# A change to a kernel

A Trainium2 kernel in raw Bass. Each change is traced through the code before it is run; then its result is given, and at the end why.

## The inputs

From the reference program:

~~~python
kernel_name = 'mk_dlrm_tower_d1_rec_r8_ea4f64'
~~~

The reference program's inputs, by name, type and shape:

~~~text
dense_ctx: float32 [1024, 16]
ids: int32 [1024, 32]
tbl_0: float32 [1000, 16]
tbl_1: float32 [12500, 16]
tbl_2: float32 [125000, 16]
tbl_3: float32 [12500, 16]
tbl_4: float32 [125000, 16]
tbl_5: float32 [1250, 16]
tbl_6: float32 [1000, 16]
tbl_7: float32 [1000, 16]
tbl_8: float32 [1250, 16]
tbl_9: float32 [125000, 16]
tbl_10: float32 [1000, 16]
tbl_11: float32 [12500, 16]
tbl_12: float32 [125000, 16]
tbl_13: float32 [125000, 16]
tbl_14: float32 [1000, 16]
tbl_15: float32 [1250, 16]
tbl_16: float32 [125000, 16]
tbl_17: float32 [12500, 16]
tbl_18: float32 [125000, 16]
tbl_19: float32 [12500, 16]
tbl_20: float32 [1000, 16]
tbl_21: float32 [12500, 16]
tbl_22: float32 [125000, 16]
tbl_23: float32 [125000, 16]
tbl_24: float32 [125000, 16]
tbl_25: float32 [1000, 16]
tbl_26: float32 [125000, 16]
tbl_27: float32 [1000, 16]
tbl_28: float32 [1250, 16]
tbl_29: float32 [1000, 16]
tbl_30: float32 [125000, 16]
tbl_31: float32 [12500, 16]
W_top1: float32 [208, 512]
b_top1: float32 [512]
W_top2: float32 [512, 256]
b_top2: float32 [256]
W_top3: float32 [256, 1]
L0_rec_W0: float32 [32, 32, 64]
L0_rec_W1: float32 [32, 64, 64]
L0_rec_W2: float32 [32, 64, 64]
~~~

## The kernel

This version passes the check below. Lines that stand in the diff are not repeated here, as marked.

~~~python
from contextlib import ExitStack
import concourse.bass as bass
from concourse import mybir
F32 = mybir.dt.float32
I32 = mybir.dt.int32
U32 = mybir.dt.uint32
ALU = mybir.AluOpType
RELU = mybir.ActivationFunctionType.Relu
SQUARE = mybir.ActivationFunctionType.Square
AX_X = mybir.AxisListType.X
B, M, D = 1024, 32, 16
K = 64
Q = 4
CHUNK = 512
PAIR = 2 * CHUNK
NP = B * D // PAIR
BP = PAIR // D
BC = CHUNK // D
GPP = BP // Q
T = M // Q
ST = 4
XT = 2
QB = 2
RING = 4
POOL_RING = 2
# ... lines 26 to 31 stand in the diff
for _p in range(2, NP):
    SLOTS += [(1, _p), (2, _p - 1)]
SLOTS += [(2, NP - 1)]
NS = len(SLOTS)
SLOT_OF = {s: i for i, s in enumerate(SLOTS)}
def v0_units(i):
    return 3 if i >= POOL_FROM else 4
# ... lines 39 to 56 stand in the diff
            return ctx.enter_context(nc.sbuf_tensor(name, shape, dt))
        def pb(name, shape):
            return ctx.enter_context(nc.psum_tensor(name, shape, F32))
        def sem(name):
            return ctx.enter_context(nc.semaphore(name))
        x0_dram = nc.dram_tensor("x0_scratch", [NP, 2 * M, PAIR], F32).ap()
        ids_sb = sb("ids_sb", [128, NP * GPP], I32)
        lim_sb = sb("lim_sb", [128, 2])
        rows_sb = sb("rows_sb", [128, NP * GPP], U32)
        gath = [sb(f"gath{i}", [128, GPP, D]) for i in range(2)]
# ... lines 67 to 82 stand in the diff
        wt3_sb = sb("wt3_sb", [128, F2 // 128])
        state = [sb(f"state{l}", [128, CHUNK]) for l in range(3)]
        z_sb = [sb(f"z{l}_sb", [128, NP, BC]) for l in range(3)]
# ... lines 86 to 91 stand in the diff
        wt2_sb = m_rep[:, spare + 2, :].rearrange("p (c f) -> p c f", f=F2)
        wt1a = m_rep[:, spare + 3, 0:F1]
        wt1b = m_rep[0:K + NCTX, spare + 3, F1:2 * F1]
        h1 = prod[:, 0:2, :, :].rearrange("p a b c -> p (a b) c")
        h2 = prod[:, 2, :, :]
        y_sb = prod[0:1, 3, 0, :]
        rep = [pb(f"rep{v}", [128, PAIR]) for v in range(2)]
        acc1 = pb("acc1", [128, CHUNK])
        acc2 = pb("acc2", [128, CHUNK])
        pair_sum = pb("pair_sum", [128, PAIR])
        acc0 = pair_sum[:, 0:CHUNK]
        acc_of = [acc0, acc1, acc2]
# ... lines 104 to 109 stand in the diff
        rows_ready = sem("rows_ready")
# ... lines 111 to 128 stand in the diff
        xb_ready = sem("xb_ready")
        unit_ready = sem("unit_ready")
        unit_used = sem("unit_used")
        pool_ready = sem("pool_ready")
        pool_used = sem("pool_used")
        state_ready = [sem(f"state_ready{l}") for l in range(3)]
        z_ready = [sem(f"z_ready{l}") for l in range(3)]
        z_in = [sem(f"z_in{i}") for i in range(2)]
        top_ready = sem("top_ready")
        top_read = sem("top_read")
        y_ready = sem("y_ready")
        out_done = sem("out_done")
        def after(eng, s, count):
            if count > 0:
                eng.wait_ge(s, count)
        def m_tiles(p, t, n):
            first = p % M_BUFS * T + t
            return m_rep[:, first:first + n, :]
# ... lines 147 to 156 stand in the diff
                eng.wait_ge(pool_ready, POOL_AT[("u", i)] + 1)
        block = ctx.enter_context(nc.Block())
        @block.sync
        def _(sp):
# ... lines 161 to 185 stand in the diff
                    for q in range(Q):
                        m = T * q + 2 * j
                        rows = x0_dram[p, m:m + 1, :]
                        src = bass.AP(rows.tensor, rows.offset, [[0, M], [1, 2 * PAIR]])
                        dst = m_tiles(p, 2 * j, 2)[M * q:M * q + M]
                        sp.dma_start(dst, src).then_inc(m_in[p % M_BUFS][j], 16)
            slot_read(sp, SLOT_OF[(2, NP - 3)])
            for src, dst in ((wt1[0:2 * K, :], wt1a), (wt1[2 * K:3 * K + NCTX, :], wt1b), (wt2, wt2_sb), (wt3, wt3_sb[:, :]),
                             (bt1, b1_sb[:, :]), (bt2, b2_sb[:, :]), (dense, z2c[K:K + NCTX, :])):
                sp.dma_start(dst, src).then_inc(top_in, 16)
            for half in range(2):
                ps = slice(NP // 2 * half, NP // 2 * half + NP // 2)
                for l, dst in ((0, z01[0:K, :]), (1, z01[K:2 * K, :]), (2, z2c[0:K, :])):
                    sp.wait_ge(z_ready[l], ps.stop)
                    v = dst.rearrange("k (p a b) -> k p a b", a=2, b=BC)
                    for a in range(2):
                        sp.dma_start(v[:, ps, a, :], z_sb[l][K * a:K * a + K, ps, :]).then_inc(z_in[half], 16)
            sp.wait_ge(y_ready, Q)
            sp.dma_start(out.rearrange("b one -> one b"), y_sb).then_inc(out_done, 16)
            sp.wait_ge(out_done, 16)
        @block.gpsimd
        def _(pool):
            def gather(first, count):
# ... lines 209 to 219 stand in the diff
                else:
                    pool.wait_ge(pool_used, at - POOL_RING + 1)
# ... lines 222 to 228 stand in the diff
                m_loaded(pool, p, T // 2 - 1)
                pool.wait_ge(xb_ready, i - POOL_FROM + 1)
                product(POOL_AT[("u", i)], m_tiles(p, T - 2, 2), xb[i % 2])
            pool.wait_ge(rows_ready, 1)
# ... lines 233 to 243 stand in the diff
            for i in range(POOL_FROM, NS):
                l, p = SLOTS[i]
                if l == 1:
                    unit(i)
                    gather(ahead, 4)
                    if p + 1 < NP:
                        layer0_product(p + 1)
                    gather(ahead + 4, 2)
                    ahead += 6
                else:
                    gather(ahead, 5)
                    unit(i)
                    gather(ahead + 5, 5)
                    ahead += 10
        @block.vector
        def _(dve):
            dve.wait_ge(ids_in, 32)
            nc.vector.tensor_scalar(rows_sb[:, :], ids_sb[:, :], lim_sb[:, 0:1], lim_sb[:, 1:2],
                                    ALU.min, ALU.add).then_inc(rows_ready, 1)
            dve.wait_ge(w0_in, 5 * 16)
# ... lines 264 to 276 stand in the diff
                                        ALU.mult).then_inc(unit_ready, 1)
            def sum_d(l, p):
# ... lines 279 to 295 stand in the diff
                    dve.wait_ge(rep0_ready, i + 1)
                for n, (v, u) in enumerate(order(i)):
                    if (v, u) == (1, 0):
# ... lines 299 to 306 stand in the diff
                        sum_d(1, p - 1)
                    if (v, u) == (1, 0) and l == 2 and 0 < p < NP - 2:
                        sum_d(0, p + 2)
                    if (v, u) == (1, 1) and l == 2 and p > 0:
                        sum_d(2, p - 1)
                    if (v, u) == (1, 1) and i == NS - 1:
                        sum_d(1, NP - 1)
            sum_d(2, NP - 1)
            dve.wait_ge(top_ready, 2 * (F1 + F2) // 128 + 1)
            for j in range(2, Q):
                nc.vector.tensor_copy(y_sb[:, B // Q * j:B // Q * j + B // Q],
                                      top[0][M * j:M * j + 1, 0:B // Q]).then_inc(y_ready, 1)
# ... lines 319 to 326 stand in the diff
                if l < 2 and p > 0:
                    act.wait_ge(rep1_ready, SLOT_OF[(l + 1, p - 1)] + 1)
                nc.scalar.activation(state[l][:, :], acc_of[l][:, :], RELU).then_inc(state_ready[l], 1)
            def relu_slot(i):
                act.wait_ge(unit_used, UNIT_BASE[i + 1])
                if i >= POOL_FROM:
                    act.wait_ge(pool_used, POOL_AT[("u", i)] + 1)
                relu_state(*SLOTS[i])
            def relu0(p):
# ... lines 336 to 348 stand in the diff
                for a in range(chunks):
                    for q in range(Q):
                        last = nc.scalar.copy(rep[v][M * q:M * q + M, CHUNK * a:CHUNK * a + CHUNK],
                                              state[l - 1][K * a + M * v:K * a + M * v + M, :])
                last.then_inc(rep1_ready if v else rep0_ready, 1)
            def copy_xb(i):
                if i < POOL_FROM:
                    return
                act.wait_ge(rep0_ready, i + 1)
# ... lines 358 to 383 stand in the diff
                    square(nxt, 0)
                if i > 3 and l == 2 and p + 2 < NP:
                    relu0(p + 2)
                at_once = 3 < i < NS - 1 and SLOTS[i + 1] == (2, SLOTS[i - 1][1])
# ... lines 388 to 395 stand in the diff
                if i > 1 and i != 3 and not at_once:
                    relu_slot(i - 1)
            relu_slot(NS - 1)
            act.wait_ge(top_in, 7 * 16)
            g = 0
            for half in range(2):
                for mt in range(F1 // 128):
                    act.wait_ge(top_ready, g + 1)
                    nc.scalar.activation(h1[:, mt, CHUNK * half:CHUNK * half + CHUNK], top[g % 4], RELU,
                                         bias=b1_sb[:, mt:mt + 1]).then_inc(top_read, 1)
                    g += 1
            for half in range(2):
                for mt in range(F2 // 128):
                    act.wait_ge(top_ready, g + 1)
                    nc.scalar.activation(h2[:, mt, CHUNK * half:CHUNK * half + CHUNK], top[g % 4], RELU,
                                         bias=b2_sb[:, mt:mt + 1]).then_inc(top_read, 1)
                    g += 1
            act.wait_ge(top_ready, g + 1)
            for j in range(2):
                nc.scalar.copy(y_sb[:, B // Q * j:B // Q * j + B // Q],
# ... lines 416 to 452 stand in the diff
                        last = nc.tensor.matmul(acc[K * a:K * a + K, :], w, src[:, k, CHUNK * a:CHUNK * a + CHUNK],
# ... lines 454 to 467 stand in the diff
                acc, w = acc_of[l], w_sb[l]
                pooled = i >= POOL_FROM
                after(pe, state_ready[l], p)
                for n, (v, u) in enumerate(order(i)):
                    pe.wait_ge(unit_ready, base + n + 1)
                    unit(acc, prod[:, (base + n) % RING], [w[:, v, 2 * u + k, :] for k in range(2)],
# ... lines 474 to 491 stand in the diff
                pe.wait_ge(z_in[half], 6 * 16)
                cols = slice(CHUNK * half, CHUNK * half + CHUNK)
                for mt in range(F1 // 128):
                    f = slice(128 * mt, 128 * mt + 128)
                    after(pe, top_read, g - 3)
                    nc.tensor.matmul(top[g % 4], wt1a[:, f], z01[:, cols], start=True, stop=False)
                    nc.tensor.matmul(top[g % 4], wt1b[:, f], z2c[:, cols], start=False, stop=True).then_inc(top_ready, 1)
                    g += 1
            for half in range(2):
                cols = slice(CHUNK * half, CHUNK * half + CHUNK)
                for mt in range(F2 // 128):
                    pe.wait_ge(top_read, max(g - 3, (half + 1) * (F1 // 128)))
                    for kt in range(F1 // 128):
                        last = nc.tensor.matmul(top[g % 4], wt2_sb[:, kt, 128 * mt:128 * mt + 128], h1[:, kt, cols],
                                                start=kt == 0, stop=kt == F1 // 128 - 1)
                    last.then_inc(top_ready, 1)
                    g += 1
            pe.wait_ge(top_read, g)
            for kt in range(F2 // 128):
                for j in range(Q):
                    last = nc.tensor.matmul(top[0][M * j:M * j + 1, 0:B // Q], wt3_sb[:, kt:kt + 1],
                                            h2[:, kt, B // Q * j:B // Q * j + B // Q],
                                            start=kt == 0, stop=kt == F2 // 128 - 1)
            last.then_inc(top_ready, 1)
def kernel(**inputs):
    import numpy as np
    import concourse.bacc as bacc
    from concourse.bass_utils import run_bass_kernel_spmd
    nc = bacc.Bacc("TRN2", target_bir_lowering=False, num_devices=1)
    tbls = [np.asarray(inputs[f"tbl_{f}"]) for f in range(M)]
    sizes = np.array([t.shape[0] for t in tbls])
    firsts = np.concatenate([[0], np.cumsum(sizes)[:-1]])
    w0 = np.asarray(inputs["L0_rec_W0"])
    k = np.arange(1, M // 2 + 1).reshape(ST, 1, Q) + np.zeros((1, M, 1), int)
    m = np.arange(M).reshape(1, M, 1) + np.zeros((ST, 1, Q), int)
    pm, ph = m.ravel(), (m + k).ravel() % M
    twice = (k.ravel() < M // 2).astype(np.float32)[:, None]
    def by_pair(a):
        return a.reshape(ST, 128, K).transpose(1, 0, 2)
# ... lines 531 to 537 stand in the diff
        return np.asarray(v).reshape(n, 128).T
    ids = np.asarray(inputs["ids"]).reshape(NP, Q, GPP, M).transpose(1, 3, 0, 2).reshape(128, -1)
    args = {
        "ids": ids,
        "limits": np.tile(np.stack([sizes - 1, firsts], 1).astype(np.float32), (Q, 1)),
# ... lines 543 to 551 stand in the diff
        "bt1": by_column(inputs["b_top1"], F1 // 128),
        "wt2": np.asarray(inputs["W_top2"]).reshape(F1 // 128, 128, F2).transpose(1, 0, 2),
        "bt2": by_column(inputs["b_top2"], F2 // 128),
        "wt3": by_column(inputs["W_top3"], F2 // 128),
        "dense": np.asarray(inputs["dense_ctx"]).T,
    }
    arrays, aps = {}, []
    for name, a in args.items():
        a = np.ascontiguousarray(a)
        arrays[f"in_{name}"] = a
        aps.append(nc.dram_tensor(f"in_{name}", a.shape, mybir.dt.from_np(a.dtype), kind="ExternalInput").ap())
    aps.append(nc.dram_tensor("out_y", (B, 1), F32, kind="ExternalOutput").ap())
    build(nc, *aps)
    r = run_bass_kernel_spmd(nc, [arrays], core_ids=[0])
    return r.results[0]["out_y"]
~~~

## The check

Each version is built for the chip and then run in the instruction-level simulator with its race detector on. The run must end, and the outputs must be finite and agree with the reference within bounds. A version can fail by a data race, a semaphore race, a deadlock, NaN or inf, wrong values, a read of memory that it has not written, or a refusal by the build. The simulator fills memory that was never written with NaN and refuses most reads of bytes that still belong to an earlier tile.

## Change 1, to the kernel above

~~~diff
--- before.py
+++ after.py
@@ -26,6 +26,9 @@
 M_BUFS = 3
 POOL_FROM = 3
 FIRST_RUN = 24
+WARM_FROM = 10
+WARM = 5
+EARLY = 2
 F1, F2 = 512, 256
 NCTX = 16
 SLOTS = [(1, 0), (2, 0), (1, 1)]
@@ -39,18 +42,20 @@
 UNIT_BASE = [0]
 for _i in range(NS):
     UNIT_BASE.append(UNIT_BASE[-1] + v0_units(_i) + 4)
+def sums_to(p):
+    return ST * (min(p, EARLY) - 1) + QB * max(p - EARLY, 0) if p > 0 else 0
 SUMS_AT = (0, 3)
 def order(i):
     if i == 0:
-        return [(0, 0), (0, 1), (1, 0), (1, 1), (0, 2), (1, 2), (0, 3), (1, 3)]
+        return [(v, u) for u in range(4) for v in range(2)]
     return [(0, u) for u in range(v0_units(i))] + [(1, u) for u in range(4)]
-POOL_SEQ = [("x", 2)]
+POOL_SEQ = [("x", p) for p in range(EARLY, 3)]
 for _i in range(POOL_FROM, NS):
     POOL_SEQ.append(("u", _i))
     if SLOTS[_i][0] == 1 and SLOTS[_i][1] + 1 < NP:
         POOL_SEQ.append(("x", SLOTS[_i][1] + 1))
 POOL_AT = {s: i for i, s in enumerate(POOL_SEQ)}
-def build(nc, ids, limits, tables, wa, wb, wd, sel, selt, w1, w2, wt1, bt1, wt2, bt2, wt3, dense, out):
+def build(nc, ids, limits, tables, wa, wb, wd, sel, early, copies, w1, w2, wt1, bt1, wt2, bt2, wt3, dense, out):
     ctx = ExitStack()
     with ctx:
         def sb(name, shape, dt=F32):
@@ -67,16 +72,15 @@
         x0c = [sb(f"x0c{i}", [2 * M, CHUNK]) for i in range(2)]
         x_rep = sb("x_rep", [128, PAIR])
         x_rot = sb("x_rot", [128, XT, PAIR])
-        xsq = sb("xsq", [2 * M, CHUNK])
+        xsq = sb("xsq", [128, CHUNK])
         sums_sq = sb("sums_sq", [128, QB, PAIR])
         m_rep = sb("m_rep", [128, M_BUFS * T, PAIR])
         wa_sb = sb("wa_sb", [128, ST, K])
         wb_sb = sb("wb_sb", [128, ST, K])
         w0_sb = sb("w0_sb", [128, ST, K])
-        wd_sb = sb("wd_sb", [2 * M, K])
-        wdiag_sb = sb("wdiag_sb", [2 * M, K])
-        sel_sb = sb("sel_sb", [2 * M, QB, 128])
-        selt_sb = sb("selt_sb", [128, QB, 2 * M])
+        wd_sb = sb("wd_sb", [128, K])
+        wdiag_sb = sb("wdiag_sb", [128, K])
+        sel_sb = sb("sel_sb", [128, QB, 128])
         w_sb = [None, sb("w1_sb", [128, 2, T, K]), sb("w2_sb", [128, 2, T, K])]
         b1_sb = sb("b1_sb", [128, F1 // 128])
         b2_sb = sb("b2_sb", [128, F2 // 128])
@@ -86,6 +90,12 @@
         xb = [sb(f"xb{i}", [128, PAIR]) for i in range(2)]
         prod = sb("prod", [128, RING, 2, PAIR])
         prod_pool = sb("prod_pool", [128, POOL_RING, 2, PAIR])
+        early_sb = xb[0][:, 0:(XT + ST) * 128]
+        sel0_sb = early_sb[:, 0:XT * 128].rearrange("p (t n) -> p t n", n=128)
+        selt_sb = early_sb[:, XT * 128:(XT + ST) * 128].rearrange("p (t n) -> p t n", n=128)
+        half_sb = xb[0][:, (XT + ST) * 128:(XT + ST) * 128 + XT * K].rearrange("p (t k) -> p t k", k=K)
+        wdiag0_sb = xb[0][:, PAIR - K:PAIR]
+        copies_sb = xb[1][:, 0:2 * 128].rearrange("p (v n) -> p v n", n=128)
         spare = (NP - 3) % M_BUFS * T
         z01 = m_rep[:, spare, :]
         z2c = m_rep[0:K + NCTX, spare + 1, :]
@@ -104,6 +114,7 @@
         top = [rep[0][:, 0:CHUNK], rep[0][:, CHUNK:PAIR], rep[1][:, 0:CHUNK], rep[1][:, CHUNK:PAIR]]
         ids_in = sem("ids_in")
         w0_in = sem("w0_in")
+        copies_in = sem("copies_in")
         w1_in = sem("w1_in")
         w2_in = sem("w2_in")
         top_in = sem("top_in")
@@ -111,18 +122,20 @@
         w0_summed = sem("w0_summed")
         w0_ready = sem("w0_ready")
         diag_summed = sem("diag_summed")
+        diag_taken = sem("diag_taken")
         diag_ready = sem("diag_ready")
         gathered = [sem(f"gathered{i}") for i in range(2)]
+        first_gathered = sem("first_gathered")
         x0_stored = sem("x0_stored")
         x0c_in = [sem(f"x0c_in{i}") for i in range(2)]
         x_in = sem("x_in")
         m_in = [[sem(f"m_in{i}_{j}") for j in range(T // 2)] for i in range(M_BUFS)]
         sums_ready = sem("sums_ready")
         sq_ready = sem("sq_ready")
-        sq_used = sem("sq_used")
+        first_sums = sem("first_sums")
+        first_sq = sem("first_sq")
+        diag_half = sem("diag_half")
         xsq_ready = sem("xsq_ready")
-        first_x = sem("first_x")
-        first_rep = sem("first_rep")
         l0_done = sem("l0_done")
         rep0_ready = sem("rep0_ready")
         rep1_ready = sem("rep1_ready")
@@ -147,10 +160,20 @@
         def m_loaded(eng, p, j):
             eng.wait_ge(m_in[p % M_BUFS][j], 16 * Q * (p // M_BUFS + 1))
         def x_multiplied(eng, p):
-            if p < 2:
-                eng.wait_ge(first_x, p + 1)
-            else:
-                eng.wait_ge(pool_ready, POOL_AT[("x", p)] + 1)
+            eng.wait_ge(pool_ready, POOL_AT[("x", p)] + 1)
+        def gathered_all(eng, p):
+            if p == 0:
+                eng.wait_ge(first_gathered, 16 * WARM_FROM)
+            eng.wait_ge(gathered[p % 2], 16 * (GPP * (p // 2 + 1) - (WARM_FROM if p % 2 == 0 else 0)))
+        def x0_stored_to(p):
+            return 16 * min(p, EARLY) + 32 * max(p - EARLY, 0)
+        def x0c_loaded(eng, p):
+            eng.wait_ge(x0c_in[p % 2], 32 * (p // 2) if p % 2 == 0 else 64 + 32 * (p // 2))
+        def first_squares(second, half):
+            tiles = sums_sq[:, :, :] if second else prod_pool[:, 0]
+            return tiles[:, :, CHUNK * half:CHUNK * half + CHUNK].rearrange("p t (b c) -> p b t c", b=2)
+        def by_block(sums):
+            return sums[:, :].rearrange("p (b t c) -> p b t c", b=2, t=2)
         def slot_read(eng, i):
             eng.wait_ge(unit_ready, UNIT_BASE[i + 1])
             if i >= POOL_FROM:
@@ -161,25 +184,33 @@
             sp.dma_start(ids_sb[:, :], ids).then_inc(ids_in, 16)
             sp.dma_start(lim_sb[:, :], limits).then_inc(ids_in, 16)
             for p in range(NP):
-                sp.wait_ge(gathered[p % 2], 16 * GPP * (p // 2 + 1))
-                for again in range(2):
+                gathered_all(sp, p)
+                rows = gath[p % 2][:, :, :].rearrange("r g d -> r (g d)")
+                if p == 1:
+                    for q in range(Q):
+                        at = M * (q // 2), PAIR // Q * (q % 2)
+                        sp.dma_start(x0c[1][at[0]:at[0] + M, at[1]:at[1] + PAIR // Q],
+                                     rows[M * q:M * q + M, :]).then_inc(x0c_in[1], 16)
+                for again in range(1 if p < EARLY else 2):
                     row = x0_dram[p, M * again:M * again + 1, :]
                     dst = bass.AP(row.tensor, row.offset, [[PAIR // Q, Q], [PAIR, M], [1, PAIR // Q]])
-                    sp.dma_start(dst, gath[p % 2][:, :, :].rearrange("r g d -> r (g d)")).then_inc(x0_stored, 16)
-                sp.wait_ge(x0_stored, 32 * (p + 1))
-                after(sp, l0_done, p - 1)
-                for a in range(2):
-                    sp.dma_start(x0c[p % 2][M * a:M * a + M, :],
-                                 x0_dram[p, 0:M, CHUNK * a:CHUNK * a + CHUNK]).then_inc(x0c_in[p % 2], 16)
-                if p > 0:
-                    x_multiplied(sp, p - 1)
-                rows = x0_dram[p, 0:1, :]
-                src = bass.AP(rows.tensor, rows.offset, [[PAIR, M], [0, Q], [1, PAIR]])
-                sp.dma_start(x_rep[:, :], src).then_inc(x_in, 16)
-                for t in range(XT):
-                    rows = x0_dram[p, 1 + Q * t:2 + Q * t, :]
-                    src = bass.AP(rows.tensor, rows.offset, [[PAIR, M], [PAIR, Q], [1, PAIR]])
-                    sp.dma_start(x_rot[:, t, :], src).then_inc(x_in, 16)
+                    sp.dma_start(dst, rows).then_inc(x0_stored, 16)
+                sp.wait_ge(x0_stored, x0_stored_to(p + 1))
+                if p > 1:
+                    after(sp, l0_done, p - 1)
+                    for a in range(2):
+                        sp.dma_start(x0c[p % 2][M * a:M * a + M, :],
+                                     x0_dram[p, 0:M, CHUNK * a:CHUNK * a + CHUNK]).then_inc(x0c_in[p % 2], 16)
+                if p >= EARLY:
+                    if p > EARLY:
+                        x_multiplied(sp, p - 1)
+                    row = x0_dram[p, 0:1, :]
+                    src = bass.AP(row.tensor, row.offset, [[PAIR, M], [0, Q], [1, PAIR]])
+                    sp.dma_start(x_rep[:, :], src).then_inc(x_in, 16)
+                    for t in range(XT):
+                        row = x0_dram[p, 1 + Q * t:2 + Q * t, :]
+                        src = bass.AP(row.tensor, row.offset, [[PAIR, M], [PAIR, Q], [1, PAIR]])
+                        sp.dma_start(x_rot[:, t, :], src).then_inc(x_in, 16)
                 if p >= M_BUFS:
                     slot_read(sp, SLOT_OF[(2, p - M_BUFS)])
                 for j in range(T // 2):
@@ -209,11 +240,13 @@
                 for n in range(first, min(first + count, NP * GPP)):
                     p, g = n // GPP, n % GPP
                     if g == 0:
-                        after(pool, x0_stored, 32 * (p - 1))
+                        after(pool, x0_stored, x0_stored_to(p - 1))
+                        if p == 3:
+                            pool.wait_ge(x0c_in[1], 16 * Q)
                     pool.indirect_dma_start(
                         out=gath[p % 2][:, g, :], out_offset=None, in_=tables,
                         in_offset=bass.IndirectOffsetOnAxis(ap=rows_sb[:, n:n + 1], axis=0),
-                    ).then_inc(gathered[p % 2], 16)
+                    ).then_inc(first_gathered if n < WARM_FROM else gathered[p % 2], 16)
             def product(at, in0, in1):
                 if at < POOL_RING:
                     pool.wait_ge(l0_done, at + 1)
@@ -222,7 +255,7 @@
                 nc.gpsimd.tensor_tensor(prod_pool[:, at % POOL_RING], in0, in1[:, None, :].to_broadcast([128, 2, PAIR]),
                                         ALU.mult).then_inc(pool_ready, 1)
             def layer0_product(p):
-                pool.wait_ge(x_in, 16 * (1 + XT) * (p + 1))
+                pool.wait_ge(x_in, 16 * (1 + XT) * (p - EARLY + 1))
                 product(POOL_AT[("x", p)], x_rot[:, :, :], x_rep)
             def unit(i):
                 l, p = SLOTS[i]
@@ -233,11 +266,11 @@
             gather(0, FIRST_RUN)
             pool.wait_ge(l0_done, 1)
             gather(FIRST_RUN, 2 * GPP - FIRST_RUN)
-            for n in range(8):
+            for n in range(7):
                 pool.wait_ge(unit_ready, 2 * n + 1)
                 gather(2 * GPP + 4 * n, 4)
             layer0_product(2)
-            for n in range(8, 10):
+            for n in range(7, 10):
                 pool.wait_ge(unit_ready, 2 * n + 1)
                 gather(2 * GPP + 4 * n, 4)
             ahead = 72
@@ -264,13 +297,12 @@
             nc.vector.tensor_tensor(w0_sb[:, 0:XT, :], wa_sb[:, 0:XT, :], wb_sb[:, 0:XT, :], ALU.add)
             nc.vector.tensor_tensor(wa_sb[:, XT:ST, :], wa_sb[:, XT:ST, :], wb_sb[:, XT:ST, :], ALU.add).then_inc(w0_summed, 1)
             dve.wait_ge(w0_summed, 1)
+            nc.vector.tensor_scalar(half_sb, w0_sb[:, 0:XT, :], 0.5, None, ALU.mult)
             nc.vector.tensor_scalar(w0_sb[:, XT:ST, :], wa_sb[:, XT:ST, :], 0.5, None, ALU.mult).then_inc(w0_ready, 1)
             dve.wait_ge(diag_summed, 1)
-            nc.vector.tensor_tensor(wdiag_sb[:, :], wd_sb[:, :], acc1[0:2 * M, 0:K], ALU.subtract).then_inc(diag_ready, 1)
-            def first_layer0(p):
-                dve.wait_ge(x_in, 16 * (1 + XT) * (p + 1))
-                nc.vector.tensor_tensor(prod_pool[:, p], x_rot[:, :, :], x_rep[:, None, :].to_broadcast([128, XT, PAIR]),
-                                        ALU.mult).then_inc(first_x, 1)
+            nc.vector.tensor_tensor(wdiag_sb[:, :], wd_sb[:, :], acc1[:, 0:K], ALU.subtract).then_inc(diag_taken, 1)
+            dve.wait_ge(diag_taken, 1)
+            nc.vector.tensor_tensor(wdiag0_sb, wdiag_sb[:, :], acc2[:, 0:K], ALU.subtract).then_inc(diag_ready, 1)
             def unit(number, in0, in1):
                 after(dve, unit_used, number - RING + 1)
                 nc.vector.tensor_tensor(prod[:, number % RING], in0, in1[:, None, :].to_broadcast([128, 2, PAIR]),
@@ -279,17 +311,8 @@
                 dve.wait_ge(state_ready[l], p + 1)
                 nc.vector.tensor_reduce(out=z_sb[l][:, p, :], in_=state[l][:, :].rearrange("k (b d) -> k b d", d=D),
                                         op=ALU.add, axis=AX_X).then_inc(z_ready[l], 1)
-            def second_chunk(l):
-                dve.wait_ge(state_ready[l], 1)
-                for q in range(Q):
-                    last = nc.vector.tensor_copy(rep[0][M * q:M * q + M, CHUNK:PAIR], state[l][K:K + M, :])
-                last.then_inc(first_rep, 1)
-                dve.wait_ge(first_rep, l + 1)
-            first_layer0(0)
             for i, (l, p) in enumerate(SLOTS):
                 base, nv = UNIT_BASE[i], v0_units(i)
-                if i < 2:
-                    second_chunk(i)
                 if i >= POOL_FROM:
                     dve.wait_ge(xb_ready, i - POOL_FROM + 1)
                 else:
@@ -299,8 +322,6 @@
                         dve.wait_ge(rep1_ready, i + 1)
                     m_loaded(dve, p, u)
                     unit(base + n, m_tiles(p, 2 * u, 2), rep[v])
-                    if (i, n) == (1, 1):
-                        first_layer0(1)
                     if (v, u) == (0, 1) and l == 1 and p < 3:
                         sum_d(0, p)
                     if (v, u) == ((1, 1) if p == 2 else (0, 1)) and l == 1 and p > 0:
@@ -319,8 +340,8 @@
         @block.scalar
         def _(act):
             for src, dst, signal in ((wa, wa_sb[:, :, :], w0_in), (wb, wb_sb[:, :, :], w0_in), (wd, wd_sb[:, :], w0_in),
-                                     (selt, selt_sb[:, :, :], w0_in), (sel, sel_sb[:, :, :], w0_in),
-                                     (w1, w_sb[1][:, :, :, :], w1_in), (w2, w_sb[2][:, :, :, :], w2_in)):
+                                     (early, early_sb, w0_in), (sel, sel_sb[:, :, :], w0_in),
+                                     (copies, copies_sb, copies_in), (w1, w_sb[1][:, :, :, :], w1_in), (w2, w_sb[2][:, :, :, :], w2_in)):
                 act.dma_start(dst, src).then_inc(signal, 16)
             def relu_state(l, p):
                 after(act, z_ready[l], p)
@@ -336,13 +357,14 @@
                 act.wait_ge(l0_done, p + 1)
                 relu_state(0, p)
             def square_x(p):
-                act.wait_ge(x0c_in[p % 2], 32 * (p // 2 + 1))
-                after(act, l0_done, p)
-                nc.scalar.activation(xsq[:, :], x0c[p % 2][:, :], SQUARE).then_inc(xsq_ready, 1)
-            def square(p, t):
-                act.wait_ge(sums_ready, QB * p + t + 1)
-                after(act, sq_used, p)
-                nc.scalar.activation(sums_sq[:, t, :], pair_sum[:, :], SQUARE).then_inc(sq_ready, 1)
+                x0c_loaded(act, p)
+                act.wait_ge(l0_done, p)
+                nc.scalar.activation(xsq[0:2 * M, :], x0c[p % 2][:, :], SQUARE).then_inc(xsq_ready, 1)
+            def square(p, n):
+                act.wait_ge(sums_ready, sums_to(p) + n + 1)
+                t = n if p < EARLY else XT + n
+                dst = prod_pool[:, p % 2, t, :] if t < XT else sums_sq[:, t - XT, :]
+                nc.scalar.activation(dst, pair_sum[:, :], SQUARE).then_inc(sq_ready, 1)
             def replicate(i, v, chunks=2):
                 l, p = SLOTS[i]
                 act.wait_ge(state_ready[l - 1], p + 1)
@@ -358,26 +380,31 @@
                 if i - 2 >= POOL_FROM:
                     act.wait_ge(pool_ready, POOL_AT[("u", i - 2)] + 1)
                 nc.scalar.copy(xb[i % 2][:, :], rep[0][:, :]).then_inc(xb_ready, 1)
-            square_x(0)
-            square(0, 0)
-            square(0, 1)
+            gathered_all(act, 0)
+            nc.scalar.activation(xsq[:, 0:PAIR // Q], gath[0][:, :, :].rearrange("r g d -> r (g d)"), SQUARE).then_inc(xsq_ready, 1)
+            act.wait_ge(first_sums, 1)
+            for half, sums in enumerate((pair_sum, rep[0])):
+                nc.scalar.activation(first_squares(0, half), by_block(sums), SQUARE).then_inc(first_sq, 1)
+            act.wait_ge(first_sums, 2)
+            nc.scalar.activation(first_squares(1, 0), by_block(rep[1]), SQUARE).then_inc(first_sq, 1)
+            for b, bank in enumerate((acc1, acc2)):
+                nc.scalar.activation(first_squares(1, 1)[:, b], bank[:, :].rearrange("p (t c) -> p t c", t=2),
+                                     SQUARE).then_inc(first_sq, 1)
             relu0(0)
-            replicate(0, 0, 1)
-            replicate(0, 1)
             relu_slot(0)
-            replicate(1, 0, 1)
             for i, (l, p) in enumerate(SLOTS):
                 if i == 0:
                     continue
                 nxt = p + 1 if l == 1 and p + 1 < NP else None
                 if i == 3:
                     relu_slot(2)
-                act.wait_ge(unit_ready, UNIT_BASE[i])
-                replicate(i, 1)
+                if i > 1:
+                    act.wait_ge(unit_ready, UNIT_BASE[i])
+                    replicate(i, 1)
                 if i < 3:
                     square_x(i)
-                    square(i, 0)
-                    square(i, 1)
+                    for n in range(ST if i < EARLY else QB):
+                        square(i, n)
                     relu0(i)
                 elif nxt is not None:
                     square_x(nxt)
@@ -388,8 +415,9 @@
                 if at_once:
                     relu_slot(i - 1)
                 if i + 1 < NS:
-                    act.wait_ge(unit_ready, UNIT_BASE[i] + v0_units(i))
-                    replicate(i + 1, 0)
+                    if i + 1 > 3:
+                        act.wait_ge(unit_ready, UNIT_BASE[i] + v0_units(i))
+                        replicate(i + 1, 0)
                     copy_xb(i + 1)
                 if i >= 3 and nxt is not None:
                     square(nxt, 1)
@@ -416,37 +444,85 @@
                                top[0][M * j:M * j + 1, 0:B // Q]).then_inc(y_ready, 1)
         @block.tensor
         def _(pe):
-            def pair_sums(p, t):
-                n = QB * p + t
-                pe.wait_ge(x0c_in[p % 2], 32 * (p // 2 + 1))
-                if t == 0:
-                    after(pe, state_ready[0], p)
+            def pair_sums(p, n):
+                x0c_loaded(pe, p)
+                if n == 0:
+                    pe.wait_ge(state_ready[0], p)
                 else:
-                    pe.wait_ge(sq_ready, n)
+                    pe.wait_ge(sq_ready, sums_to(p) + n)
+                t = n if p < EARLY else XT + n
+                w = sel0_sb[:, t, :] if t < XT else sel_sb[:, t - XT, :]
                 for a in range(2):
-                    last = nc.tensor.matmul(pair_sum[:, CHUNK * a:CHUNK * a + CHUNK], sel_sb[M * a:M * a + M, t, :],
+                    last = nc.tensor.matmul(pair_sum[:, CHUNK * a:CHUNK * a + CHUNK], w[M * a:M * a + M, :],
                                             x0c[p % 2][M * a:M * a + M, :], start=True, stop=True)
                 last.then_inc(sums_ready, 1)
-            def layer0(p):
-                pe.wait_ge(sq_ready, QB * p + QB)
+            def first_pair_sums():
+                gathered_all(pe, 0)
+                rows = gath[0][:, :, :].rearrange("r g d -> r (g d)")
+                c = PAIR // Q
+                pe.wait_ge(diag_ready, 1)
+                for sel_of, banks in ((sel0_sb, (pair_sum[:, 0:CHUNK], pair_sum[:, CHUNK:PAIR], rep[0][:, 0:CHUNK], rep[0][:, CHUNK:PAIR])),
+                                      (sel_sb, (rep[1][:, 0:CHUNK], rep[1][:, CHUNK:PAIR], acc1[:, :], acc2[:, :]))):
+                    for t in range(2):
+                        for q in range(Q):
+                            last = nc.tensor.matmul(banks[q][:, c * t:c * t + c], sel_of[M * q:M * q + M, t, :],
+                                                    rows[M * q:M * q + M, :], start=True, stop=True)
+                    last.then_inc(first_sums, 1)
+            def layer0_tile(w, src, start, stop):
+                for a in range(2):
+                    last = nc.tensor.matmul(acc0[K * a:K * a + K, :], w, src[:, CHUNK * a:CHUNK * a + CHUNK],
+                                            start=start, stop=stop)
+                return last
+            def first_diagonal(b):
+                c = PAIR // Q
+                if b == 1:
+                    pe.wait_ge(diag_half, 1)
+                for a in range(2):
+                    q = 2 * a + b
+                    last = nc.tensor.matmul(acc0[K * a:K * a + K, c * b:c * b + c], wdiag0_sb[M * q:M * q + M, :],
+                                            xsq[M * q:M * q + M, 0:c], start=False, stop=False)
+                if b == 0:
+                    last.then_inc(diag_half, 1)
+            def first_layer0():
+                pe.wait_ge(xsq_ready, 1)
+                pe.wait_ge(first_sq, 2)
+                layer0_tile(half_sb[:, 0, :], prod_pool[:, 0, 0, :], True, False)
+                first_diagonal(0)
+                layer0_tile(half_sb[:, 1, :], prod_pool[:, 0, 1, :], False, False)
+                first_diagonal(1)
+                pe.wait_ge(first_sq, 5)
                 for t in range(QB):
-                    for a in range(2):
-                        last = nc.tensor.matmul(acc0[K * a:K * a + K, :], w0_sb[:, XT + t, :],
-                                                sums_sq[:, t, CHUNK * a:CHUNK * a + CHUNK], start=t == 0, stop=False)
-                last.then_inc(sq_used, 1)
-                x_multiplied(pe, p)
-                at = p if p < 2 else POOL_AT[("x", p)] % POOL_RING
-                for t in range(XT):
-                    for a in range(2):
-                        last = nc.tensor.matmul(acc0[K * a:K * a + K, :], w0_sb[:, t, :],
-                                                prod_pool[:, at, t, CHUNK * a:CHUNK * a + CHUNK], start=False, stop=False)
-                if p >= 2:
+                    last = layer0_tile(w0_sb[:, XT + t, :], sums_sq[:, t, :], False, t == QB - 1)
+                last.then_inc(l0_done, 1)
+            def layer0_sums(p):
+                pe.wait_ge(sq_ready, sums_to(p + 1))
+                if p < EARLY:
+                    for t in range(XT):
+                        layer0_tile(half_sb[:, t, :], prod_pool[:, p % 2, t, :], t == 0, False)
+                for t in range(QB):
+                    layer0_tile(w0_sb[:, XT + t, :], sums_sq[:, t, :], p >= EARLY and t == 0, False)
+            def layer0_rest(p):
+                if p >= EARLY:
+                    x_multiplied(pe, p)
+                    at = POOL_AT[("x", p)] % POOL_RING
+                    for t in range(XT):
+                        last = layer0_tile(w0_sb[:, t, :], prod_pool[:, at, t, :], False, False)
                     last.then_inc(pool_used, 1)
                 pe.wait_ge(xsq_ready, p + 1)
+                w = wdiag0_sb if p < EARLY else wdiag_sb
                 for a in range(2):
-                    last = nc.tensor.matmul(acc0[K * a:K * a + K, :], wdiag_sb[M * a:M * a + M, :],
+                    last = nc.tensor.matmul(acc0[K * a:K * a + K, :], w[M * a:M * a + M, :],
                                             xsq[M * a:M * a + M, :], start=False, stop=True)
                 last.then_inc(l0_done, 1)
+            def copy_state(i, v):
+                l = SLOTS[i][0] - 1
+                pe.wait_ge(state_ready[l], SLOTS[i][1] + 1)
+                if i > 0:
+                    pe.wait_ge(unit_ready, UNIT_BASE[i] if i == 1 else UNIT_BASE[i - 1] + v0_units(i - 1))
+                for a in range(2):
+                    last = nc.tensor.matmul(rep[v][:, CHUNK * a:CHUNK * a + CHUNK], copies_sb[K * a:K * a + K, v, :],
+                                            state[l][K * a:K * a + K, :], start=True, stop=True)
+                last.then_inc(rep1_ready if v else rep0_ready, 1)
             def unit(acc, src, ws, start, stop, used):
                 for k, w in enumerate(ws):
                     for a in range(2):
@@ -454,14 +530,21 @@
                                                 start=start and k == 0, stop=stop and k == 1)
                 last.then_inc(used, 1)
             pe.wait_ge(w0_ready, 1)
-            for t in range(QB):
-                last = nc.tensor.matmul(acc1[0:2 * M, 0:K], selt_sb[:, t, :], w0_sb[:, XT + t, :], start=t == 0, stop=t == QB - 1)
+            for acc, w, first in ((acc1, w0_sb[:, XT:ST, :], XT), (acc2, half_sb, 0)):
+                for t in range(2):
+                    last = nc.tensor.matmul(acc[:, 0:K], selt_sb[:, first + t, :], w[:, t, :], start=t == 0, stop=t == 1)
             last.then_inc(diag_summed, 1)
-            pair_sums(0, 0)
-            pair_sums(0, 1)
+            pe.wait_ge(first_gathered, 16 * WARM_FROM)
             pe.wait_ge(diag_ready, 1)
-            layer0(0)
             pe.wait_ge(w1_in, 16)
+            for _ in range(WARM):
+                nc.tensor.matmul(acc2[0:K, :], w_sb[1][:, 0, 0, :], w_sb[1][:, 0, :, :].rearrange("p t k -> p (t k)"),
+                                 start=True, stop=True)
+            first_pair_sums()
+            first_layer0()
+            pe.wait_ge(copies_in, 16)
+            copy_state(0, 0)
+            copy_state(0, 1)
             pe.wait_ge(w2_in, 16)
             for i, (l, p) in enumerate(SLOTS):
                 base, nv = UNIT_BASE[i], v0_units(i)
@@ -474,18 +557,35 @@
                          n == 0, not pooled and n == nv + 3, unit_used)
                     if i >= 3 and l == 1 and p + 1 < NP and n in SUMS_AT:
                         pair_sums(p + 1, SUMS_AT.index(n))
-                    if i < 2 and n == 7:
-                        pair_sums(i + 1, 0)
-                    if i in (1, 2) and n == 1:
-                        pair_sums(i, 1)
-                    if i in (1, 2) and n == 3:
-                        layer0(i)
+                    if i == 0 and n == 7:
+                        copy_state(1, 0)
+                        pair_sums(1, 0)
+                        copy_state(1, 1)
+                        pair_sums(1, 1)
+                    if i == 1 and n < 2:
+                        pair_sums(1, 2 + n)
+                    if i == 1 and n == 2:
+                        layer0_sums(1)
+                        layer0_rest(1)
+                    if i == 1 and n == 3:
+                        copy_state(2, 0)
+                    if (i, n) == (1, 7):
+                        pair_sums(2, 0)
+                    if (i, n) == (2, 1):
+                        pair_sums(2, 1)
+                    if (i, n) == (2, 3):
+                        layer0_sums(2)
+                    if (i, n) == (2, 4):
+                        layer0_rest(2)
+                    if (i, n) == (2, 5):
+                        copy_state(3, 0)
                 if pooled:
                     at = POOL_AT[("u", i)]
                     pe.wait_ge(pool_ready, at + 1)
                     unit(acc, prod_pool[:, at % POOL_RING], [w[:, 0, T - 2 + k, :] for k in range(2)], False, True, pool_used)
                 if i >= 3 and l == 1 and p + 1 < NP:
-                    layer0(p + 1)
+                    layer0_sums(p + 1)
+                    layer0_rest(p + 1)
             pe.wait_ge(top_in, 7 * 16)
             g = 0
             for half in range(2):
@@ -531,7 +631,8 @@
     sel = np.zeros((M, ST * 128), np.float32)
     sel[pm, np.arange(ST * 128)] = 1
     sel[ph, np.arange(ST * 128)] = 1
-    sel = sel.reshape(M, ST, 128)[:, XT:]
+    sel = np.tile(sel.reshape(M, ST, 128), (Q, 1, 1))
+    copies = np.tile(np.eye(K, dtype=np.float32).reshape(K, 2, 1, M), (2, 1, Q, 1)).reshape(128, 2, 128)
     def by_tile(w):
         return np.asarray(w).reshape(Q, T, 2, M, K).transpose(0, 3, 2, 1, 4).reshape(128, 2, T, K)
     def by_column(v, n):
@@ -543,9 +644,10 @@
         "tables": np.concatenate(tbls, axis=0),
         "wa": by_pair(w0[pm, ph]),
         "wb": by_pair(np.where(twice, w0[ph, pm], np.zeros_like(w0[ph, pm]))),
-        "wd": np.tile(w0[np.arange(M), np.arange(M)], (2, 1)),
-        "sel": np.tile(sel, (2, 1, 1)),
-        "selt": np.tile(sel.transpose(2, 1, 0), (1, 1, 2)),
+        "wd": np.tile(w0[np.arange(M), np.arange(M)], (Q, 1)),
+        "sel": sel[:, XT:],
+        "early": np.concatenate([sel[:, :XT], sel.transpose(2, 1, 0)], axis=1).reshape(128, -1),
+        "copies": copies,
         "w1": by_tile(inputs["L0_rec_W1"]),
         "w2": by_tile(inputs["L0_rec_W2"]),
         "wt1": np.asarray(inputs["W_top1"]),
~~~

### Trace

1. The diff, in order.
- Constants: `WARM_FROM`=10, `WARM`=5, `EARLY`=2.
- `sums_to` is new. `order(0)` alternates v. `POOL_SEQ` starts from `EARLY`.
- `build` gains `early` and `copies` and drops `selt`.
- `xsq`, `wd_sb`, `wdiag_sb` and `sel_sb` go to 128 partitions. Views of `xb[0]` and `xb[1]` hold early constants.
- Semaphores `copies_in`, `diag_taken`, `first_gathered`, `first_sums`, `first_sq`, `diag_half` come. `sq_used`, `first_x`, `first_rep` go.
- Sync: pair 1 goes from `gath[1]` to `x0c[1]` directly, and x_rep/x_rot load only for p>=2.
- Pool: gather counts, x_in offset, product one step earlier.
- Vector: `half_sb`, `wdiag0_sb`; `first_layer0` and `second_chunk` removed.
- Scalar: first squares, `square`, fewer `replicate` calls.
- Tensor: `first_pair_sums`, `first_layer0`, `copy_state`, split layer 0, warm matmuls.
- Host: tiled `sel`, `early`, `copies`, `wd`.

2. Views. `early_sb` covers columns 0..767 of `xb[0]`, `half_sb` 768..895, `wdiag0_sb` 960..1023: disjoint. Host `early` is (128, 2+4, 128) = 768 columns. `selt_sb` starts at 256, where the four transposed tiles start. `copies` is (128,2,128) into `xb[1][:,0:256]`. The argument order matches the dictionary order. SBUF shrinks, since `selt_sb` disappears.

3. Are the views overwritten too soon? `xb[1]` is first rewritten by `copy_xb(3)`, which waits `rep0_ready` >= 4. The fourth increment is on the last matmul of `copy_state(3, 0)`, the last reader of `copies_sb`. `xb[0]` is rewritten by `copy_xb(4)`. Its last readers are pair 1's, before l0_done 2, on which `relu0(1)` waited. Both hold.

4. Setup. `w0_in` 80 is wa, wb, wd, early, sel: five DMAs. `half_sb` reads `w0_sb[:, 0:XT]`, written by the add ahead of the one that signals `w0_summed`. The Trainium skill (TensorE page) gives VectorE a strict FIFO queue, so the later completion covers it. Acc1 sums selt tiles 2,3 and acc2 selt tiles 0,1 with halved weights. `wdiag0_sb` is read only after `diag_ready`, and its read of `wdiag_sb` follows `diag_taken`. Each subtraction has one PSUM input. The algebra fits (xi+xj)²/2 less the squares.

5. Gather counts. n=0..9 raise `first_gathered` to 160; n=10..15 raise `gathered[0]` to 96 = 16*(16-10). Pair 2 wants 16*(32-10)=352. Could n=32 fill the 96? It waits `l0_done` 1 and `x0_stored` 16, which together come after all readers of pair 0 passed that wait. Pair 3's first gather waits `x0_stored` 32 and `x0c_in[1]` 64, so both readers of `gath[1]` are covered. Stores total 16, 32, 64, 96, matching `x0_stored_to`; sync waits for each batch before the next.

6. First sums. Row tile q writes bank q at columns 256t. Is a bank shared by different row tiles? Within a group each bank gets one q only, so no. Banks acc1/acc2 were read by Vector before `diag_ready`, which Tensor waits for; warm matmuls come after that. Scalar reads blocks as b,t,c: pair_sum is q=0,1 and rep[0] is q=2,3, landing at column 512*half+256b, which is 256q. The second group puts rep[1], acc1, acc2 into `sums_sq` likewise. `first_sq` reaches 2, 3, 5.

7. First layer 0. acc0 is the first bank of pair_sum; `first_sq` 2 shows it has been read. Diagonal b=0 uses row tiles 0 and 2 into partitions 0-63 and 64-127: different quadrants. b=1 uses row tiles 1 and 3 in the same quadrants; could they collide with b=0? `diag_half` is waited on. Columns 256b of chunk a are pair columns 256(2a+b)=256q, matching `xsq[M*q...]`. Start is set only on the first tile, for both halves. Row start 96 is an allowed tile position.

8. Copies. copies[k,v,32q+m] = 1 for k%64 = 32v+m, which reproduces the replicate loop. `copy_state(0,*)` follows `first_sq` 5, so rep banks are free. `copy_state(1,*)` waits unit_ready 8, all of slot 0. `copy_state(2,0)` waits 12 and `(3,0)` waits 20: v0 units done. Rep1 for slots 2 onward remains Scalar's after unit_ready 16. Does `rep0_ready` mix writers? Scalar's fifth increment waits unit_ready 27, which needs the fourth. Ordered.

9. State reuse. `relu0(2)` waits rep1_ready 3, Scalar's own, but Tensor's `copy_state(2,0)` also reads state[0]. `relu0(2)` additionally waits l0_done 3, issued by Tensor later in program order. Closed.

10. Removed `sq_used`: `square_x(p)` now waits `l0_done` >= p before `square(p,·)`, so `sums_sq` and prod_pool[:,1] are free. For p=1 `sums_ready` goes 1..4, `sums_to(2)`=4; pair 2 uses 5,6; `sums_to(3)`=6. Pool products 0 and 1 wait l0_done 1 and 2, covering prod_pool slots 0 and 1.

11. Sync values. x0c[1]: 64 for p=1, 96 for p=3. x0c[0]: 32 for p=2. x_in for p=2 is 48. Pairs 0 and 1 store rows 0..31 only; their m loads read m<=30 plus one row, at most row 31. x_rot, reaching row 39, is only for doubled pairs.

12. Deadlock, slot 1: Tensor after unit 3 waits for `relu0(1)`. Scalar has passed `relu_slot(0)` and four squares, fed by `pair_sums(1,0..3)`; l0_done 2 is issued at n=2, and z_ready[0] 1 comes from Vector in slot 0. Vector's unit 15 needs unit_used 12, already given. Scalar then takes `replicate(2,1)` at unit_ready 16.

13. Slot 2: `pair_sums(2,0)` needs gathers 32..47, whose last wait is unit_ready 7. `layer0_rest(2)` at n=4 needs pool_ready 1; the product needs unit_ready 13 and x_in 48. `relu0(2)` needs z_ready[0] 2, summed at Vector's second unit of slot 2. `copy_state(3,0)` at n=5 needs state_ready[0] 3 and 20 units; `copy_xb(3)` follows on Scalar. Nothing there needs `relu_slot(1)`. No cycle. Gathers 60..63 need unit_ready 15, before pair 3 is stored.

14. Middle and last trips: slot 3 onward does pair_sums at n=0,3, then `layer0_sums` with start at t=0, `layer0_rest` with stop; the last l=1 slot skips it. Counts stay as in step 10.

15. No fault appears. The riskiest access is `xb[0]`/`xb[1]` holding constants until the copies; step 3's `rep0_ready` wait closes it, and `diag_half` closes the bank question. The forecast is a pass, with residual risk in unprinted lines.

Verdict before the run: it passes the check (chance of passing: 85 in 100).

### Result

The version passed the check. It also gave the right result on a Trainium2 chip.

## Why change 1 passed

A near version failed with a data race:

~~~text
PsumBankConflict: PSUM bank conflict (core 0): PE WRITE(pair_sum) and the earlier PE WRITE(pair_sum) both use PSUM bank 6, partitions 0-31, and nothing orders them: the earlier instruction is PE instruction #28 and engine PE is only synchronized with PE instructions through #17. PSUM collision: two Tensor Engine matmuls from different row tiles (stationary operands at SBUF partitions 0 and 32, tiling mode 32x64) write the same PSUM bank quadrant (partitions 0-63 and 0-63) without ordering. The PE array runs different row tiles of one tiling mode concurrently; on trn2 this is NRT error 1004 (PSUM_COLLISION) at 4 or more fp32 columns per matmul and silently wrong sums at 1-2 columns.
[cut]
~~~

From that version to this one:

~~~diff
--- before.py
+++ after.py
@@ -135,4 +135,5 @@
         first_sums = sem("first_sums")
         first_sq = sem("first_sq")
+        diag_half = sem("diag_half")
         xsq_ready = sem("xsq_ready")
         l0_done = sem("l0_done")
@@ -475,14 +476,19 @@
             def first_diagonal(b):
                 c = PAIR // Q
+                if b == 1:
+                    pe.wait_ge(diag_half, 1)
                 for a in range(2):
                     q = 2 * a + b
-                    nc.tensor.matmul(acc0[K * a:K * a + K, c * b:c * b + c], wdiag0_sb[M * q:M * q + M, :],
-                                     xsq[M * q:M * q + M, 0:c], start=False, stop=False)
+                    last = nc.tensor.matmul(acc0[K * a:K * a + K, c * b:c * b + c], wdiag0_sb[M * q:M * q + M, :],
+                                            xsq[M * q:M * q + M, 0:c], start=False, stop=False)
+                if b == 0:
+                    last.then_inc(diag_half, 1)
             def first_layer0():
                 pe.wait_ge(xsq_ready, 1)
                 pe.wait_ge(first_sq, 2)
-                for t in range(XT):
-                    layer0_tile(half_sb[:, t, :], prod_pool[:, 0, t, :], t == 0, False)
-                    first_diagonal(t)
+                layer0_tile(half_sb[:, 0, :], prod_pool[:, 0, 0, :], True, False)
+                first_diagonal(0)
+                layer0_tile(half_sb[:, 1, :], prod_pool[:, 0, 1, :], False, False)
+                first_diagonal(1)
                 pe.wait_ge(first_sq, 5)
                 for t in range(QB):
~~~

The riskiest place is `first_diagonal`, which adds the diagonal of pair 0 into `acc0`, one bank of `pair_sum`. Call b=0 uses stationary rows from partitions 0 and 64; call b=1 uses rows from 32 and 96. For each a, both calls write the same 64 output partitions, `K * a` onward, in column ranges 0-255 and 256-511 of one bank.

Disjoint columns do not help. The Trainium skill (PSUM page) says that two TensorE writes from different row tiles of one tiling mode must not meet in one bank and quadrant, and that software has to order them. Inside one call the outputs lie at partitions 0-63 and 64-127, so they do not meet.

The passing code puts `.then_inc(diag_half, 1)` on the last matmul of b=0 and `pe.wait_ge(diag_half, 1)` before b=1. The near version had neither. Its message names bank 6, row tiles at partitions 0 and 32, mode 32x64, and Tensor instruction #28 as the earlier write, while Tensor was synchronized with its own instructions only through #17 at the later one. That fits the a=0 matmuls of the two calls. The `half_sb` tile between them stood in both versions and did not order them for the checker.

`first_pair_sums` also uses four row tiles, but each q keeps to its own bank within a group.

The trace in hindsight. The forecast was right. Step 7 decided it: it asked whether b=1 could collide with b=0 in the same quadrants and closed that with `diag_half`, the very lines missing from the near version. Step 6 closed the neighbouring risk by giving each q its own bank. The recounts agree, among them 96 and 352 for the gathers, 12 and 20 for the copies, 27 for the fifth `rep0_ready`, and 12 for unit 15. The pass settles the doubts about the slot order and the left-out lines as far as the check reaches. The correct result on the chip is a separate observation.

To carry over. When a change splits a matmul into row tiles at partitions 0, 32, 64 and 96, list bank and output quadrants for each, and require a semaphore wait or an explicit drain between different row tiles of one tiling mode that share both, even with disjoint columns or another matmul between them.
